# A change to a kernel

A Trainium2 kernel in raw Bass. Each change is traced through the code before it is run; then its result is given, and at the end why.

## The inputs

The reference program's inputs, by name, type and shape:

~~~text
x: float32 [6250, 512]
src: int32 [100000]
dst: int32 [100000]
L0_gnn_W1: float32 [512, 256]
L0_gnn_b1: float32 [256]
L0_gnn_W2: float32 [256, 512]
L0_gnn_b2: float32 [512]
L0_mix_kqv_w: float32 [512, 1536]
L0_mix_kqv_b: float32 [1536]
L0_mix_proj_w: float32 [512, 512]
L0_mix_proj_b: float32 [512]
L0_mix_n1_g: float32 [512]
L0_mix_n1_b: float32 [512]
L0_mix_n2_g: float32 [512]
L0_mix_n2_b: float32 [512]
L0_mix_mlp_w1: float32 [512, 512]
L0_mix_mlp_b1: float32 [512]
L0_mix_mlp_w2: float32 [512, 512]
L0_mix_mlp_b2: float32 [512]
L0_mix_w: float32 [256, 512]
L0_ffn_fc1_w: float32 [256, 512]
L0_ffn_fc1_b: float32 [256]
L0_ffn_fc2_w: float32 [256, 256]
L0_ffn_fc2_b: float32 [256]
~~~

## The kernel

This version passes the check below. Parts that the changes do not touch are left out, as marked.

~~~python
from contextlib import ExitStack
import numpy as np
import concourse.bass as bass
from concourse import mybir
F32, F32R, F16, BF16, I32 = (mybir.dt.float32, mybir.dt.float32r, mybir.dt.float16, mybir.dt.bfloat16,
                              mybir.dt.int32)
ALU, ACT = mybir.AluOpType, mybir.ActivationFunctionType
N, D, E = 6250, 512, 100000
P, NT = 125, 50
STEPS = NT // 2
HID, M, HL = 256, 256, 256
KC, KH = D // 128, HID // 128
RW = HID + 1
EDGE_ROWS, EDGE_COLS = P, E // P
COLS = 1024
PAIRS = E // 256 + NT
BP = 4
BATCHES = PAIRS // BP
RING = 3 * BP
# ... lines 20 to 45 left out
def pair_counts():
# ... lines 47 to 54 left out
    done = lambda v: start + sum(third[:v])
    assert done(len(third)) == PAIRS
    assert all(done(lag + u - 1) >= PAIRS - NT + 2 * u + 2 for u in range(STEPS))
    return turn, second, between, third, lag
def spread(count, parts):
# ... lines 60 to 71 stand in the diff
        self.j, self.s = u // 2, u % 2
        self.g = u + STEPS * max(0, phase - 1)
        self.n = self.g
        self.b, self.loads = self.n % 2, self.n // 2
def each_step(phase):
    return [Step(phase, u) for u in range(STEPS)]
def build_program(nc, d):
    ctx = ExitStack()
    with ctx:
# ... lines 81 to 85 left out
        def sem(name):
            counters.append(new_sem(name))
            return counters[-1]
# ... lines 89 to 92 left out
        ACC = sb("acc", NT * RW)
        STEP_WORDS, CONST_WORDS = 12736, 6600
        EDGE_WORDS, LATE_WORDS, ATT_WORDS = 2560, 2 * KC * (D + HID + M), 2 * KC * (2 * D + M)
        with ExitStack() as shared:
            WEIGHTS, STEP, CONST = (shared.enter_context(nc.sbuf_tensor("sb_" + name, [128, words], F32)) for name, words in (
# ... lines 98 to 102 left out
        XH, XL = sb("x_high", XT_WORDS), sb("x_low", XT_WORDS)
# ... lines 104 to 125 left out
        acc = ACC[:, :].rearrange("p (t f) -> p t f", f=RW)
# ... lines 127 to 151 left out
        gnn2_w, fc1e, fc2_w, hT3 = late(KH, D), late(2, HL), late(2, HL), late(2, KC, 2 * P)
# ... lines 153 to 161 left out
        ident = const(128)
        pmat = const(KH, D)
        b1_bc, bv_bc, bvp_bc, mb2_bc, b2_bc, fb2_bc = (
# ... lines 165 to 171 left out
        kqb, m1b, f1b, mean_w = const(2 * KC), const(KC), const(2), const(128)
# ... lines 173 to 177 left out
        stat6 = const(2, 6)
# ... lines 179 to 182 left out
        mvs, tiny, quiet, pool_tiny = const(2, 2), const(1), const(2), const(2)
        s1_ = carver(STEP)
        s1_(2, KC, 2 * P)
        xt = s1_(2, KC, 2 * P)
        xh, xl = (v[:, :].rearrange("p (s c r) -> p s c r", s=2, c=KC) for v in (XH, XL))
# ... lines 188 to 202 left out
        s3_ = carver(STEP)
        x3, y3, h3, gT3 = s3_(2, 2, D), s3_(2, 2, D), s3_(2, D), s3_(KC, 2 * P)
        z3 = x3
        z4 = [s3_(2, D) for _ in range(3)] + [v[:, s] for v in (x3, y3) for s in (0, 1)]
        z_of = lambda t: z4[SLOT[t.u]]
        accT, t4, xn4 = s3_(KH, 2 * P), s3_(D), s3_(D)
        ll, llT, gT4, dlt, quarter = s3_(HL), s3_(2, P), s3_(2, P), s3_(HL), s3_(HL)
        ve, rs, up, nm4, mv4 = s3_(2, 2), s3_(2, 2), s3_(2, 2), s3_(2, 2), s3_(2, 2, 2)
        nms = s3_(2)
        interp, fc1_t = (z4[h].rearrange("p a (b c) -> p (a b) c", c=HL) for h in (0, 1))
        bank = [ctx.enter_context(nc.psum_tensor(f"bank{i}", [128, 512], F32)) for i in range(6)]
# ... lines 214 to 219 stand in the diff
        table = nc.dram_tensor("hidden_rows", [N, HID], F32).ap()
        y_d = nc.dram_tensor("y_rows", [N, D], F32).ap()
        z_d = nc.dram_tensor("z_rows", [N, D], F32).ap()
# ... lines 223 to 225 left out
        all_engines = sem("phase_end")
        pair = lambda name: [sem(name + "0"), sem(name + "1")]
        e_in, c_in, proj_in, late_in, rows_in = (sem(n) for n in (
            "edges_in", "sort_consts_in", "proj_in", "late_in", "late_rows_in"))
        gnn_in, r_in, w_in, w2_in, v_in, iota_in = (new_sem(n) for n in (
            "r_weights_in", "norm_weights_in", "k_weights_in", "q_weights_in", "v_weights_in", "slot_numbers_in"))
# ... lines 232 to 238 stand in the diff
        split, k_mm, w_mm, w_ok, sq, ex, nx, v_mm, kpn_ok = (sem(n) for n in (
            "x_split", "kq_products", "kqw_products", "kqw_rows", "kq_squared", "exps",
            "square_sums", "v_products", "kp_scaled"))
        (h_rows, tr, h_t, feat, feat_c, r_up, r_ok, kadd, hk_mm, qn, qt, qtc,
         y_mm, y_read, zadd, z_ok, m_mm, hits, g_mm, g_add, x_high) = (sem(n) for n in (
# ... lines 244 to 246 left out
        r_high, r_low = sem("r_high_halves"), sem("r_low_halves")
        a_tr, a_t, a_mm = sem("acc_transposed"), sem("accT"), sem("w2_products")
        y_ok = pair("y_rows")
        with_b2, x1_ok, var_ok, rs_ok, llr, ll_tr, ll_t, f1, gl, f2, dl, xu, o_ok = (sem(n) for n in (
# ... lines 251 to 255 left out
        ev_fc = sem("fc_in")
        dve_self, pool_self = sem("dve_self"), sem("pool_self")
        dve_own = [sem(f"dve_own{i}") for i in range(4)]
# ... lines 259 to 268 left out
        def _(sp):
            def load_rows(t):
                sp.dma_start(x_in[0:P, t.b], x_d[:, t.u * 2:t.u * 2 + 2, :]).then_inc(x_ld[t.b], 16)
            def load_xt(t):
                sp.dma_start(xt[:, t.b].rearrange("p a b -> p (a b)"),
                             d["x_t"][:, t.u * (KC * 2 * P):(t.u + 1) * (KC * 2 * P)]).then_inc(xt_ld[t.b], 16)
# ... lines 275 to 284 left out
            for t, s in ((ident, "ident"), (iota_p, "iota_p"), (after_tile, "after_tile"), (part4, "part4")):
# ... lines 286 to 295 left out
            for t in each_step(1):
                sp.wait_ge(w_mm, t.g * 2 + 3)
# ... lines 298 to 305 left out
            for t in each_step(2):
                if t.u + 2 < STEPS:
                    sp.wait_ge(v_mm, t.u + 2)
                    load_xt(passes[t.n + 2])
                store_y(t)
            sp.wait_ge(v_mm, STEPS + 1)
# ... lines 312 to 321 left out
            def load_z(u):
                k = SLOT[u]
                if USE[u] > 0:
                    sp.wait_ge(o_st[k], 16 * USE[u] + 1)
                elif k < 3:
                    sp.wait_ge(ev("pe_fc1"), 1)
                else:
                    sp.wait_ge(zadd, STEPS + 1)
                    sp.wait_ge(h_rows, STEPS + 1)
                    z_stored(steps[STEPS - 2])
                    z_stored(steps[STEPS - 1])
                z_stored(steps[u])
                sp.dma_start(z4[k][0:P], rows(z_d)[:, u * 2:u * 2 + 2, :]).then_inc(z_ld[k], 16)
            def store_z(t):
                sp.wait_ge(z_ok, t.u + 2)
# ... lines 337 to 339 left out
            def late_io(v):
                a, b = v, v - LAG
                if 0 < a <= STEPS:
# ... lines 343 to 349 stand in the diff
                    load_xd(steps[a + 1].j, steps[a + 1].s)
                if a + 2 < STEPS:
                    sp.wait_ge(zadd, a + 2)
# ... lines 353 to 362 stand in the diff
                load_xd(0, s)
                load_yd(0, s)
            for t, s in ((mb2_bc, "L0_mix_mlp_b2"), (b2_bc, "L0_gnn_b2")):
# ... lines 366 to 370 left out
            for k in range(7):
                sp.wait_ge(o_st[k], 16 * SLOT.count(k) + 1)
        @block.gpsimd
        def _(pool):
            blank = float(np.array((KEY_BASE + BLANK_TILE) << (SRC_BITS + 7) | 127 << DST_BITS, np.int32).view(np.float32))
            def loads(done, pairs):
# ... lines 377 to 382 left out
            for odd, value in ((0, blank), (1, -blank)):
                pool.memset(keys[0].rearrange("p (h c) -> p h c", c=2)[:, :, odd], value).then_inc(ev("blanks"), 1)
# ... lines 385 to 391 left out
            def pool_seq(inst):
                pool_n[0] += 1
                inst.then_inc(pool_self, 1)
# ... lines 395 to 406 left out
            def low_halves(t):
                pool.wait_ge(r_high, t.u + 2)
                high, low = parted_h[t.b][0:P, :, 0:HID], parted_h[t.b][0:P, :, HID:2 * HID]
                pool.tensor_tensor(low, acc[0:P, t.u * 2:t.u * 2 + 2, 0:HID], high, ALU.subtract).then_inc(r_low, 1)
# ... lines 411 to 422 left out
            def gathers(end):
                for n in range(issued[0], min(end, PAIRS)):
                    if n == 0:
                        pool.wait_ge(w_mm, STEPS * 2 + 1)
                    if n >= RING:
                        pool.wait_ge(g_mm, n - RING + 2)
                    for h in (0, 1):
                        pool.indirect_dma_start(
                            out=ring[:, n % RING * 2 + h, 0:HID], out_offset=None, in_=table,
                            in_offset=bass.IndirectOffsetOnAxis(ap=row_of[:, n, h:h + 1], axis=0)
                            ).then_inc(gathered[n % RING], 16)
                issued[0] = max(issued[0], min(end, PAIRS))
# ... lines 435 to 462 stand in the diff
            pe.wait_ge(ev("consts"), 1)
            def mean(bk, raw, n):
# ... lines 465 to 472 left out
            mean(BA, gnn1_raw, HID).then_inc(made("gnn1_mean")[0], 1)
# ... lines 474 to 517 left out
            bias_row(BC, v_raw).then_inc(made("v_raw")[0], 1)
            means("q", q_raw, folded_q, vb_q, wt, (BG, BH[:, 0:M], BH[:, M:2 * M]))
            pe.wait_ge(*made("v_gained"))
            mean(BC, v_raw, D).then_inc(made("v_mean")[0], 1)
# ... lines 522 to 527 left out
            def k_products(t, m):
                if m == 0:
                    pe.wait_ge(split, t.n + 2)
                pe.wait_ge(sq, t.g * 2 + 1)
                product((BA, BE)[m][0:P, :], t, m, w1_parts, WK, D).then_inc(k_mm, 1)
                pe.wait_ge(w_ok, t.g * 2 + 1)
                pe.wait_ge(r_up, t.u * 2 + 1)
                product((BB, BF)[m][0:P, :], t, m, w1_parts, WR, HID + M).then_inc(w_mm, 1)
# ... lines 536 to 543 left out
            def sort_part(u):
# ... lines 545 to 549 left out
                elif u == SORTED + 2:
                    pe.wait_ge(ev("past"), 1)
                    pe.matmul(BH[:, 0:PAIRS], ones_h[0:NT, :], past[0:NT, :], start=True, stop=True).then_inc(ev("pe_tiles"), 1)
# ... lines 553 to 560 left out
            def phase1(t, last):
# ... lines 562 to 569 left out
                pe.wait_ge(x_ld[t.b], t.loads * 16 + 17)
# ... lines 571 to 598 left out
            def groups(count):
                for n in range(group_at[0], group_at[0] + count):
                    if n % BP == 0:
                        pe.wait_ge(hits, n // BP + 2)
                    pe.wait_ge(gathered[n % RING], 32 * (n // RING + 1))
                    if n >= 2:
                        pe.wait_ge(g_add, n)
                    for h in (0, 1):
                        bk, one_hot, row = (BE, BH)[n % 2], hit[n // BP % 2][:, n % BP * 2 + h, :], ring_h[:, n % RING * 2 + h]
                        if h == 0:
                            pe.matmul(bk[0:P, 0:RW], one_hot, row[:, LOW_AND_ONE], start=True, stop=False)
                        mm = pe.matmul(bk[0:P, 0:HID], one_hot, row[:, HIGH], start=False, stop=False)
                        if h == 1:
                            mm = pe.matmul(bk[0:P, 0:RW], one_hot, row[:, LOW_AND_ONE], start=False, stop=True)
                    mm.then_inc(g_mm, 1)
                group_at[0] += count
            def phase2(t, last):
                banks, counts = (BC, BD), spread(SECOND[t.u], 8)
                for m in (0, 1):
# ... lines 618 to 625 left out
                    if m == 1:
                        mm.then_inc(v_mm, 1)
# ... lines 628 to 680 left out
            pe.wait_ge(g_add, group_at[0] + 1)
# ... lines 682 to 689 left out
            def transposes(t):
                pe.wait_ge(h_rows, t.g + 2)
                pe.wait_ge(h_t, t.g * 2 + 1)
                for bk, cs in ((BF, (0, 1)), (BG, (2, 3))):
                    for i, c in enumerate(cs):
                        for m in (0, 1):
                            last = pe.transpose(bk[:, i * 250 + m * P:i * 250 + m * P + P],
                                                h3[0:P, m, c * 128:(c + 1) * 128], ident[0:P, 0:P])
                    last.then_inc(tr, 1)
            def features(t, i):
                bk = (BA, BB)[i]
                pe.wait_ge(h_t, t.g * 2 + 3)
                pe.wait_ge(feat_c, t.g * 2 + i + 1)
                if i == 1:
                    pe.wait_ge(dl, max(1, t.u - LAG + 1))
                for c in (2 * i, 2 * i + 1):
                    for k in range(KC):
                        last = pe.matmul(bk[:, (c % 2) * 250:(c % 2) * 250 + 2 * P],
                                         mlp1_w[:, k, c * 128:(c + 1) * 128], hT3[:, t.s, k, :],
                                         start=k == 0, stop=k == KC - 1)
                last.then_inc(feat, 1)
            def mlp2(t, i):
                pe.wait_ge(feat_c, t.u * 2 + i + 2)
                for m in (0, 1):
                    for k in (2 * i, 2 * i + 1):
                        mm = pe.matmul((BC, BD)[m][0:P, :], gT3[:, k, m * P:(m + 1) * P], mlp2_w[:, k, :],
                                       start=k == 0, stop=k == KC - 1)
                if i == 1:
                    mm.then_inc(m_mm, 1)
            def tail_weights():
                pe.wait_ge(ev_fc, 33)
                for i in range(2):
                    for k in range(i, i + 3):
                        mm = pe.matmul(BC[:, i * HL:(i + 1) * HL], interp[:, k, i * 128:(i + 1) * 128], fc1_t[:, k, :],
                                       start=k == i, stop=k == i + 2)
# ... lines 725 to 736 stand in the diff
                pe.wait_ge(a_t, t.u + 2)
                for m in (0, 1):
# ... lines 739 to 744 stand in the diff
                pe.wait_ge(z_ok, min(STEPS, t.u + LAG) + 1)
                for c in (0, 1):
                    mm = pe.transpose(BC[:, c * P:(c + 1) * P], ll[0:P, c * 128:(c + 1) * 128], ident[0:P, 0:P])
                mm.then_inc(ll_tr, 1)
            def fc1(t):
                pe.wait_ge(ll_t, t.u + 2)
# ... lines 751 to 762 stand in the diff
            steps = each_step(0)
            transposes(steps[0])
# ... lines 765 to 804 stand in the diff
            act.wait_ge(ev("consts"), 1)
            def stats(t):
                act.wait_ge(x_ld[t.b], t.loads * 16 + 17)
                act.wait_ge(st_sq, t.u + 1)
                for i in (0, 1):
                    act.activation(stat_junk[0:P, i], x_in[0:P, t.b, i], ACT.Copy,
                                   accum_out=sum_x[0:P, bass.ds(t.u * 2 + i, 1)]).then_inc(st_sum, 1)
                act.wait_ge(st_sum, t.u * 2 + 3)
                act.activation(nmean[0:P, bass.ds(t.u * 2, 2)], sum_x[0:P, bass.ds(t.u * 2, 2)], ACT.Copy,
                               scale=-1.0 / D).then_inc(st_mean, 1)
# ... lines 815 to 819 left out
            def copy_hT(t, dst):
                for i, bk in ((0, BF), (1, BG)):
                    act.wait_ge(tr, t.g * 2 + i + 2)
                    act.copy(dst[:, t.s, 2 * i:2 * i + 2, :].rearrange("p a b -> p (a b)"), bk[:, 0:500]).then_inc(h_t, 1)
            def exps(t, banks, used):
# ... lines 825 to 829 left out
                act.activation(nxd[0:P, :], hsq[0:P, :], ACT.Copy, scale=-0.5).then_inc(nx, 1)
                act.wait_ge(nx, t.g + 2)
                used(t)
                for m in (0, 1):
                    act.wait_ge(w_ok, t.g * 2 + m + 2)
                    act.activation(kp[0:P, m], kw[0:P, m], ACT.Exp, bias=nxd[0:P, m:m + 1]).then_inc(ex, 1)
            def next_step(t):
                return Step(t.phase, t.u + 1)
            def high_parts(t, used, value):
                act.wait_ge(xt_ld[t.b], t.loads * 16 + 17)
                act.wait_ge(used, value + 1)
                act.copy(xh[:, t.b].bitcast(F32R), xt[:, t.b]).then_inc(x_high, 1)
# ... lines 842 to 844 left out
            for t in each_step(1):
# ... lines 846 to 848 left out
                exps(t, (BA, BE), lambda t: act.wait_ge(kadd, t.u + 1))
# ... lines 850 to 855 left out
                act.activation(acc[0:P, t.u * 2:t.u * 2 + 2, 0:HID], rt[0:P], ACT.Relu).then_inc(r_ok, 1)
                act.wait_ge(r_st[t.b], 16 * (t.u // 2) + 1)
                act.activation(parted_h[t.b][0:P, :, 0:HID], rt[0:P], ACT.Relu).then_inc(r_high, 1)
                if 0 < t.u < STEPS - 1:
                    stats(next_step(t))
                if t.u == SORTED + 5:
                    act.wait_ge(ev("rows_listed"), 1)
                    for raw, off, n in ((v_raw, WV, D), (q_raw, WQ, D), (folded_q, WQW, M)):
                        mm = act.copy(w2_parts[:, 0, :, off:off + n].bitcast(F32R), raw)
                    mm.then_inc(ev("qv_high"), 1)
            def phase2(t, last):
                exps(t, (BA, BG), lambda t: act.wait_ge(qn, t.u + 1))
# ... lines 868 to 873 stand in the diff
            act.activation(tmp_a[0:P, :], mv[0:P, :, 1], ACT.Sqrt, bias=eps_c[0:P, 1:2]).then_inc(ev("a_s3"), 1)
            act.wait_ge(ev("v_s3"), 1)
            def norm_rows(t):
                act.wait_ge(y_ld[t.s], t.j * 16 + 17)
                act.wait_ge(tr, t.g * 2 + 1)
                for m in (0, 1):
                    last = act.activation(h3[0:P, m], y3[0:P, t.s, m], ACT.Identity,
                                          scale=s12[0:P, t.u * 2 + m:t.u * 2 + m + 1], bias=nm12[0:P, t.u * 2 + m:t.u * 2 + m + 1])
                last.then_inc(h_rows, 1)
            def gelus(t, i):
                act.wait_ge(feat, t.g * 2 + i + 2)
                for c in (2 * i, 2 * i + 1):
                    mm = act.activation(gT3[:, c, :], (BA, BB)[i][:, (c % 2) * 250:(c % 2) * 250 + 250], ACT.Gelu,
                                        bias=m1b[:, c:c + 1])
                mm.then_inc(feat_c, 1)
# ... lines 889 to 895 stand in the diff
                act.copy(llT.rearrange("p a b -> p (a b)"), BC[:, 0:2 * P]).then_inc(ll_t, 1)
            def tail_gelus(t):
# ... lines 898 to 917 stand in the diff
            norm_rows(steps[0])
            copy_hT(steps[0], hT3)
            for v in range(LAST):
                a, b = v, v - LAG
# ... lines 922 to 927 left out
                    gelus(steps[a], 0)
                if 0 <= b < STEPS:
# ... lines 930 to 947 stand in the diff
            n_self = [0]
            def seq(inst):
                n_self[0] += 1
                inst.then_inc(dve_self, 1)
                dve.wait_ge(dve_self, n_self[0] + 1)
# ... lines 953 to 974 left out
            def sort_op(inst):
                sort_n[0] += 1
                inst.then_inc(sort_ok, 1)
# ... lines 978 to 1031 left out
            def low_parts(t):
                dve.wait_ge(x_high, t.n + 2)
                dve.tensor_tensor(xl[:, t.b].bitcast(F32R), xt[:, t.b], xh[:, t.b], ALU.subtract).then_inc(split, 1)
# ... lines 1035 to 1106 left out
            class Chain:
                def __init__(self, s, per):
                    self.sem, self.per = s, per
                def start(self, t):
                    self.t, self.n = t, 0
                def __call__(self, inst):
                    self.n += 1
                    inst.then_inc(self.sem, 1)
                def wait(self):
# ... lines 1116 to 1138 stand in the diff
                    last_keys = sorted_keys.bitcast(I32).rearrange("p (q c) -> p q c", c=256)[:, :, 255]
                    ts(last_bits, last_keys, SRC_BITS + 7, ALU.logical_shift_right)
                    ts(last_tile, last_bits, float(KEY_BASE), ALU.subtract)
                    dve.tensor_tensor(within, last_tile.unsqueeze(2).to_broadcast([128, 4, NT]),
                                      iota_p[:, 0:NT].unsqueeze(1).to_broadcast([128, 4, NT]), ALU.is_le
# ... lines 1144 to 1149 left out
                elif u == SORTED + 1:
# ... lines 1151 to 1153 left out
                    dve.tensor_scalar(past[0:NT, :], iota_g[0:NT, :], end_g[0:NT, 0:1], None, ALU.is_ge).then_inc(ev("past"), 1)
# ... lines 1155 to 1177 left out
            for t in each_step(1):
# ... lines 1179 to 1185 left out
                for m in (0, 1):
                    kqw_rows(t, m, (BB, BF)[m][0:P, HID:HID + M], bkw_bc, m + 1)
                    dve.wait_ge(r_high, t.u + 1)
                    dve.scalar_tensor_tensor(out=rt[0:P, m], in0=(BB, BF)[m][0:P, 0:HID], scalar=s1[0:P, t.u * 2 + m:t.u * 2 + m + 1],
                                             in1=b1_bc[0:P, :], op0=ALU.mult, op1=ALU.add).then_inc(r_up, 1)
# ... lines 1191 to 1193 left out
                dve.tensor_tensor(kps[0:P], kps[0:P], kp[0:P], ALU.add).then_inc(kadd, 1)
# ... lines 1195 to 1203 left out
            def add_groups(count):
                for n in range(added[0], added[0] + count):
                    if n % BP == 0:
                        _, here = nc.values_load_multi_w_load_instructions(
                            pair_off[0:1, n:n + BP], engines=[mybir.EngineType.DVE], min_val=0, max_val=(NT - 1) * RW,
                            skip_runtime_bounds_check_because="the offsets are clamped where they are written")
                        offs.update(zip(range(n, n + BP), here))
                    dve.wait_ge(g_mm, n + 2)
                    if n > 0:
                        dve.wait_ge(g_add, n + 1)
                    dst = ACC[0:P, bass.ds(offs[n], RW)]
                    dve.tensor_tensor(dst, dst, (BE, BH)[n % 2][0:P, 0:RW], ALU.add).then_inc(g_add, 1)
                    if n % BP == BP - 1 and n // BP + 2 < BATCHES:
                        one_hots(n // BP + 2)
                added[0] += count
            dve.wait_ge(w_mm, STEPS * 2 + 1)
# ... lines 1220 to 1228 left out
            add_groups(TURN // 2)
            dve.wait_ge(ev("qv_high"), 1)
            for raw, off, n in ((v_raw, WV, D), (q_raw, WQ, D), (folded_q, WQW, M)):
                mm = dve.tensor_tensor(w2_parts[:, 1, :, off:off + n].bitcast(F32R), raw, w2_parts[:, 0, :, off:off + n],
                                       ALU.subtract)
# ... lines 1234 to 1240 stand in the diff
                own.wait()
                own(dve.tensor_scalar(tiny[0:1, 0:1], stat6[0:1, 0, 0:1], 1.0, None, ALU.mult))
                for m in (0, 1):
# ... lines 1244 to 1250 stand in the diff
            dve.wait_ge(ev("pe_kptv"), 1)
            for i, bk in ((0, BC), (1, BD)):
                dve.tensor_copy(kptv[:, 2 * i:2 * i + 2, :].rearrange("p a b -> p (a b)"), bk[:, :])
            dve.drain().then_inc(ev("kptv"), 1)
            q_rows(Step(2, 0))
# ... lines 1256 to 1260 left out
            def phase2(t, more, last):
                counts = spread(SECOND[t.u], 8)
# ... lines 1263 to 1267 left out
                own2.wait()
                own2(dve.tensor_scalar(den[0:P, :], den[0:P, :], 256.0 * EPS_ATTN, None, ALU.add))
                own2.wait()
                own2(dve.reciprocal(rden[0:P, :], den[0:P, :]))
                own2.wait()
                own2(dve.tensor_tensor(rden[0:P, :], rden[0:P, :], sinv12[0:P, bass.ds(t.u * 2, 2)], ALU.mult))
                own2.wait()
                dve.wait_ge(qt, t.u + 1)
                for m in (0, 1):
                    mm = dve.tensor_scalar(kpn[0:P, m], kp[0:P, m], rden[0:P, m:m + 1], None, ALU.mult)
                mm.then_inc(qn, 1)
# ... lines 1279 to 1287 stand in the diff
                dve.wait_ge(y_st[t.s], t.j * 16 + 1)
                for m, bk in enumerate((BC, BD)):
                    dve.wait_ge(y_mm, t.u * 2 + m + 2)
                    dve.scalar_tensor_tensor(out=y_out[0:P, t.s, m], in0=bk[0:P, :], scalar=s12[0:P, bass.ds(t.u * 2 + m, 1)],
                                             in1=bvp_bc[0:P, :], op0=ALU.mult, op1=ALU.add).then_inc(y_read, 1)
                    add_groups(counts[6 + m])
                dve.wait_ge(y_read, t.u * 2 + 3)
                row_stats(y_out[0:P, t.s], t, own2).then_inc(y_ok[t.s], 1)
# ... lines 1296 to 1312 left out
            own3, own4 = Chain(dve_own[2], 1), Chain(dve_own[3], 8)
            dve.wait_ge(rows_in, 7 * 16 + 1)
            seq(dve.tensor_scalar(fb2_bc[:, :], fb2_bc[:, :], 0.5, None, ALU.mult))
            def skip_rows(t):
# ... lines 1317 to 1319 left out
                dve.tensor_tensor(z3[0:P, t.s], x3[0:P, t.s], y3[0:P, t.s], ALU.add).then_inc(zadd, 1)
# ... lines 1321 to 1323 left out
            def z_rows(t):
                own3.wait()
                dve.wait_ge(m_mm, t.u + 2)
                for m, bk in ((0, BC), (1, BD)):
                    mm = dve.tensor_tensor(z3[0:P, t.s, m], z3[0:P, t.s, m], bk[0:P, :], ALU.add)
                mm.then_inc(z_ok, 1)
            def add_b2(t):
                dve.wait_ge(z_ld[SLOT[t.u]], 16 * USE[t.u] + 17)
                dve.wait_ge(g_add, PAIRS - NT + 2 * t.u + 2 + 1)
                z = z_of(t)
                for m in (0, 1):
                    mm = dve.scalar_tensor_tensor(out=z[0:P, m], in0=b2_bc[0:P, :], scalar=acc[0:P, t.u * 2 + m, HID:RW],
                                                  in1=z[0:P, m], op0=ALU.mult, op1=ALU.add)
                mm.then_inc(with_b2, 1)
# ... lines 1338 to 1354 stand in the diff
                    mm = dve.bn_aggr(mv4[0:P, t.s, m, :], stat6[0:P, m, :])
                own4(mm)
                own4.wait()
                dve.tensor_scalar(ve[0:P, t.s], mv4[0:P, t.s, :, 1], EPS1, None, ALU.add).then_inc(var_ok, 1)
            def ll_rows(t):
                z = z_of(t)
                dve.wait_ge(rs_ok, t.u + 2)
# ... lines 1362 to 1371 stand in the diff
                dve.wait_ge(ll_tr, t.u + 1)
                dve.scalar_tensor_tensor(out=ll[0:P], in0=cols[:, :, 0], scalar=nms[0:P, t.s:t.s + 1], in1=cols[:, :, 1],
                                         op0=ALU.add, op1=ALU.add).then_inc(llr, 1)
                dve.wait_ge(llr, t.u + 2)
                own4(dve.scalar_tensor_tensor(out=quarter[0:P], in0=ll[0:P], scalar=-0.25, in1=fb2_bc[0:P, :],
                                              op0=ALU.mult, op1=ALU.add))
# ... lines 1378 to 1389 stand in the diff
                    o = z_of(t)[0:P, m].rearrange("p (c m) -> p c m", m=2)
                    mm = dve.tensor_tensor(o, o, dlt[0:P].unsqueeze(2).to_broadcast([P, HL, 2]), ALU.add)
                mm.then_inc(o_ok, 1)
            steps = each_step(0)
# ... lines 1394 to 1414 stand in the diff
    "L0_mix_proj_b": (D,), "L0_mix_n1_g": (D,), "L0_mix_n1_b": (D,), "L0_mix_n2_g": (D,), "L0_mix_n2_b": (D,),
    "L0_mix_mlp_w1": (D, D), "L0_mix_mlp_b1": (D,), "L0_mix_mlp_w2": (D, D), "L0_mix_mlp_b2": (D,),
    "L0_ffn_fc1_b": (HL,), "L0_ffn_fc2_b": (HL,),
# ... lines 1418 to 1453 left out
~~~

## The check

Each version is built for the chip and then run in the instruction-level simulator with its race detector on. The run must end, and the outputs must be finite and agree with the reference within bounds. A version can fail by a data race, a semaphore race, a deadlock, NaN or inf, wrong values, a read of memory that it has not written, or a refusal by the build. The simulator fills memory that was never written with NaN and refuses most reads of bytes that still belong to an earlier tile.

## Change 1, to the kernel above

~~~diff
--- before.py
+++ after.py
@@ -60,12 +60,11 @@
     return [count * (i + 1) // parts - count * i // parts for i in range(parts)]
 TURN, SECOND, BETWEEN, THIRD, LAG = pair_counts()
 LAST = STEPS + LAG
-MORE_SLOTS = STEPS + 5 - LAG
+MORE_SLOTS = STEPS + 3 - LAG
 SLOT = [u % 3 if u < MORE_SLOTS else (3 + u - MORE_SLOTS) % 7 for u in range(STEPS)]
 USE = [SLOT[:u].count(SLOT[u]) for u in range(STEPS)]
-GATHERED = next(v for v in range(LAST) if TURN + sum(SECOND) + BETWEEN + sum(THIRD[:v]) + RING >= PAIRS)
-BY_POOL = GATHERED + 2 - LAG
-assert MORE_SLOTS >= 4 and BY_POOL > MORE_SLOTS
+IN_BANKS = STEPS - LAG + 1
+assert MORE_SLOTS >= 4 and IN_BANKS >= 1
 class Step:
     def __init__(self, phase, u):
         self.phase, self.u = phase, u
@@ -214,6 +213,14 @@
         BA, BB, BC, BD, BE, BF = bank
         turn_bank = ctx.enter_context(nc.psum_tensor("turn_bank", [128, COLS], F32))
         BG, BH = turn_bank[:, 0:512], turn_bank[:, 512:1024]
+        def x1_of(t, m):
+            if t.u < IN_BANKS:
+                return z_of(t)[0:P, m]
+            return ((BF, BG), (BA, BD))[t.u % 2][m][0:P, :]
+        def sums_bank(t):
+            return BF if t.u <= IN_BANKS else BB
+        def fc1_out(t):
+            return BD if t.u + LAG < STEPS else BC[:, 2 * P:4 * P]
         def rows(t):
             return t.rearrange("(p t) f -> p t f", t=NT)
         x_d, out_d = rows(d["x"]), rows(d["out"])
@@ -232,7 +239,6 @@
         x_ld, xt_ld, x3_ld, y_ld = (pair(n) for n in ("x_in", "xT_in", "x3_in", "y_in"))
         r_st, y_st, z_st = (pair(n) for n in ("r_stored", "y_stored", "z_stored"))
         z_ld, o_st = ([sem(f"{n}{k}") for k in range(7)] for n in ("z_in", "out_stored"))
-        pool_b2, pool_o, b2_rows = sem("z_with_b2_by_pool"), sem("out_rows_by_pool"), sem("b2_rows")
         gathered = [new_sem(f"gathered{k}") for k in range(RING)]
         st_sum, st_mean, st_sq, scaled = (sem(n) for n in ("stat_sums", "stat_means", "stat_squares", "row_scales"))
         sort_ok, sort_tr = sem("sort_exchanges"), sem("keys_transposed")
@@ -343,7 +349,10 @@
                     store_z(steps[a - 1])
                 if 0 <= b + 2 < MORE_SLOTS:
                     load_z(b + 2)
-                if MORE_SLOTS <= b + 4 < STEPS:
+                if v == STEPS:
+                    for u in range(MORE_SLOTS, b + 5):
+                        load_z(u)
+                elif v > STEPS and b + 4 < STEPS:
                     load_z(b + 4)
                 if 0 < a and a + 1 < STEPS:
                     z_stored(steps[a - 1])
@@ -353,10 +362,7 @@
                     sp.wait_ge(h_rows, a + 2)
                     load_yd(steps[a + 2].j, steps[a + 2].s)
                 if 0 <= b < STEPS:
-                    if b < BY_POOL:
-                        sp.wait_ge(o_ok, b + 2)
-                    else:
-                        sp.wait_ge(pool_o, b - BY_POOL + 2)
+                    sp.wait_ge(o_ok, b + 2)
                     sp.dma_start(out_d[:, b * 2:b * 2 + 2, :], z4[SLOT[b]][0:P]).then_inc(o_st[SLOT[b]], 16)
             steps = each_step(0)
             for s in (0, 1):
@@ -435,28 +441,12 @@
             def roots(t):
                 pool.wait_ge(var_ok, t.u + 2)
                 pool.tensor_tensor(rs[0:P, t.s], ve[0:P, t.s], neg_half[0:P, :], ALU.pow).then_inc(rs_ok, 1)
-            def out_rows(t):
-                pool.wait_ge(dl, t.u + 2)
-                pool.wait_ge(xu, t.u + 2)
-                for m in (0, 1):
-                    o = z_of(t)[0:P, m].rearrange("p (c m) -> p c m", m=2)
-                    mm = pool.tensor_tensor(o, o, dlt[0:P].unsqueeze(2).to_broadcast([P, HL, 2]), ALU.add)
-                mm.then_inc(pool_o, 1)
-            def add_b2(t):
-                pool.wait_ge(z_ld[SLOT[t.u]], 16 * USE[t.u] + 17)
-                pool.wait_ge(b2_rows, t.u - BY_POOL + 2)
-                z = z_of(t)[0:P]
-                pool.tensor_tensor(z, z, h3[0:P], ALU.add).then_inc(pool_b2, 1)
             steps = each_step(0)
             for v in range(LAST):
                 gathers(TURN + sum(SECOND) + BETWEEN + sum(THIRD[:v]) + RING)
                 b = v - LAG
                 if 0 <= b + 1 < STEPS:
                     roots(steps[b + 1])
-                if BY_POOL <= b < STEPS:
-                    out_rows(steps[b])
-                if BY_POOL <= b + 2 < STEPS:
-                    add_b2(steps[b + 2])
         @block.tensor
         def _(pe):
             pe.wait_ge(ev("counters_set"), 1)
@@ -725,12 +715,15 @@
                 mm.then_inc(ev("pe_fc1"), 1)
                 pe.wait_ge(ev("a_fc1"), 1)
             def acc_transposes(t):
-                pe.wait_ge(h_t, min(2 * STEPS, (t.u + LAG) * 2) + 1)
-                pe.wait_ge(x1_ok, t.u + 1)
+                if t.u <= IN_BANKS:
+                    pe.wait_ge(h_t, min(2 * STEPS, (t.u + LAG) * 2) + 1)
+                    pe.wait_ge(x1_ok, t.u + 1)
+                else:
+                    pe.wait_ge(dl, t.u - 1)
                 pe.wait_ge(g_add, PAIRS - NT + 2 * t.u + 2 + 1)
                 for c in range(KH):
                     for m in (0, 1):
-                        mm = pe.transpose(BF[:, c * 250 + m * P:c * 250 + (m + 1) * P],
+                        mm = pe.transpose(sums_bank(t)[:, c * 250 + m * P:c * 250 + (m + 1) * P],
                                           acc[0:P, t.u * 2 + m, c * 128:(c + 1) * 128], ident[0:P, 0:P])
                 mm.then_inc(a_tr, 1)
             def w2_products(t):
@@ -739,6 +732,24 @@
                     for c in range(KH):
                         mm = pe.matmul((BF, BG)[m][0:P, :], accT[:, c, m * P:(m + 1) * P], gnn2_w[:, c, :],
                                        start=c == 0, stop=c == KH - 1)
+                mm.then_inc(a_mm, 1)
+            def x1_opened(t, m):
+                pe.wait_ge(with_b2, t.u + 2)
+                if t.u >= IN_BANKS + 2:
+                    pe.wait_ge(xu, t.u)
+                    pe.wait_ge(llr, t.u)
+                else:
+                    pe.wait_ge(h_t, 2 * STEPS + 1)
+                    pe.wait_ge(x1_ok, IN_BANKS + 1)
+                    pe.wait_ge(feat_c, 2 * STEPS + 1)
+                    pe.wait_ge(z_ok, STEPS + 1)
+                pe.matmul(x1_of(t, m), ident[0:P, 0:P], z_of(t)[0:P, m], start=True, stop=False)
+            def x1_products(t):
+                pe.wait_ge(a_t, t.u + 2)
+                for m in (0, 1):
+                    for c in range(KH):
+                        mm = pe.matmul(x1_of(t, m), accT[:, c, m * P:(m + 1) * P], gnn2_w[:, c, :],
+                                       start=False, stop=c == KH - 1)
                 mm.then_inc(a_mm, 1)
             def ll_transposes(t):
                 pe.wait_ge(llr, t.u + 2)
@@ -751,12 +762,14 @@
                 pe.wait_ge(gl, t.u + 1)
                 for h in (0, 1):
                     for i in (0, 1):
-                        mm = pe.matmul(BD[:, h * P:(h + 1) * P], fc1e[:, i, h * 128:(h + 1) * 128], llT[:, i, :],
+                        mm = pe.matmul(fc1_out(t)[:, h * P:(h + 1) * P], fc1e[:, i, h * 128:(h + 1) * 128], llT[:, i, :],
                                        start=i == 0, stop=i == 1)
                 mm.then_inc(f1, 1)
             def fc2(t):
                 pe.wait_ge(gl, t.u + 2)
                 pe.wait_ge(dl, t.u + 1)
+                if t.u + LAG >= STEPS:
+                    pe.wait_ge(a_t, min(STEPS, t.u + 3) + 1)
                 for c in (0, 1):
                     mm = pe.matmul(BB[0:P, 0:HL], gT4[:, c, :], fc2_w[:, c, :], start=c == 0, stop=c == 1)
                 mm.then_inc(f2, 1)
@@ -765,40 +778,55 @@
             for v in range(LAST):
                 a, b = v, v - LAG
                 counts = spread(THIRD[v], 4)
-                if 0 <= b + 1 < STEPS and a < STEPS:
-                    acc_transposes(steps[b + 1])
                 if a < STEPS:
+                    if 0 <= b + 1:
+                        acc_transposes(steps[b + 1])
                     features(steps[a], 0)
                     groups(counts[0])
-                if 0 <= b + 1 < STEPS:
-                    w2_products(steps[b + 1])
-                if a >= STEPS:
-                    groups(counts[0] + counts[1])
-                if 0 <= b < STEPS:
-                    ll_transposes(steps[b])
-                if a < STEPS:
+                    if 0 <= b + 1:
+                        w2_products(steps[b + 1])
+                    if 0 <= b:
+                        ll_transposes(steps[b])
                     features(steps[a], 1)
-                if 0 <= b < STEPS:
-                    fc1(steps[b])
-                if a < STEPS:
+                    if 0 <= b:
+                        fc1(steps[b])
                     groups(counts[1])
                     pe.wait_ge(z_ok, a + 1)
                     if a == 2:
                         tail_weights()
-                    if b >= 0:
+                    if 0 <= b:
                         pe.wait_ge(gl, b + 2)
                     mlp2(steps[a], 0)
-                groups(counts[2])
-                if 0 <= b < STEPS:
+                    groups(counts[2])
+                    if 0 <= b:
+                        fc2(steps[b])
+                    mlp2(steps[a], 1)
+                    if a + 1 < STEPS:
+                        pe.wait_ge(x1_ok, max(0, b + 2) + 1)
+                        transposes(steps[a + 1])
+                    groups(counts[3])
+                    if a + 1 == STEPS:
+                        acc_transposes(steps[b + 2])
+                else:
+                    more = b + 2 < STEPS
+                    if a == STEPS:
+                        for m in (0, 1):
+                            x1_opened(steps[b + 1], m)
+                        x1_products(steps[b + 1])
+                    ll_transposes(steps[b])
+                    if more:
+                        acc_transposes(steps[b + 2])
+                        x1_opened(steps[b + 2], 0)
+                    groups(counts[0])
+                    fc1(steps[b])
+                    if more:
+                        x1_opened(steps[b + 2], 1)
+                    groups(counts[1])
                     fc2(steps[b])
-                if a < STEPS:
-                    mlp2(steps[a], 1)
-                if a + 1 < STEPS:
-                    pe.wait_ge(x1_ok, max(0, b + 2) + 1)
-                    transposes(steps[a + 1])
-                groups(counts[3])
-                if a + 1 >= STEPS and b + 2 < STEPS:
-                    acc_transposes(steps[b + 2])
+                    groups(counts[2])
+                    if more:
+                        x1_products(steps[b + 2])
+                    groups(counts[3])
         @block.scalar
         def _(act):
             act.wait_ge(ev("counters_set"), 1)
@@ -868,6 +896,10 @@
                 act.wait_ge(qt, t.u + 2)
                 act.wait_ge(y_mm, t.u * 2 + 1)
                 act.copy(qpT.rearrange("p a b -> p (a b)"), BF[:, 0:500]).then_inc(qtc, 1)
+                if t.u + 2 < STEPS:
+                    high_parts(Step(2, t.u + 2), v_mm, t.u + 1)
+            for u in (0, 1):
+                high_parts(Step(2, u), w_mm, STEPS * 2)
             for t in each_step(2):
                 phase2(t, t.u == STEPS - 1)
             phase_end(act, 1)
@@ -889,7 +921,7 @@
             def copy_accT(t):
                 act.wait_ge(a_tr, t.u + 2)
                 act.wait_ge(a_mm, t.u + 1)
-                act.copy(accT.rearrange("p a b -> p (a b)"), BF[:, 0:500]).then_inc(a_t, 1)
+                act.copy(accT.rearrange("p a b -> p (a b)"), sums_bank(t)[:, 0:500]).then_inc(a_t, 1)
             def copy_llT(t):
                 act.wait_ge(ll_tr, t.u + 2)
                 act.wait_ge(f1, t.u + 1)
@@ -898,20 +930,13 @@
                 act.wait_ge(f1, t.u + 2)
                 act.wait_ge(f2, t.u + 1)
                 for h in (0, 1):
-                    mm = act.activation(gT4[:, h, :], BD[:, h * P:(h + 1) * P], ACT.Gelu, bias=f1b[:, h:h + 1])
+                    mm = act.activation(gT4[:, h, :], fc1_out(t)[:, h * P:(h + 1) * P], ACT.Gelu, bias=f1b[:, h:h + 1])
                 mm.then_inc(gl, 1)
-            def counted_b2(t):
-                act.wait_ge(g_add, PAIRS - NT + 2 * t.u + 2 + 1)
-                act.wait_ge(tr, STEPS * 2 + 1)
-                act.wait_ge(pool_b2, t.u - BY_POOL + 1)
-                for m in (0, 1):
-                    mm = act.activation(h3[0:P, m], b2_bc[0:P, :], ACT.Copy, scale=acc[0:P, t.u * 2 + m, HID:RW])
-                mm.then_inc(b2_rows, 1)
             def scaled_rows(t):
                 act.wait_ge(llr, t.u + 2)
                 z = z_of(t)
                 for m in (0, 1):
-                    mm = act.activation(z[0:P, m], z[0:P, m], ACT.Identity, scale=up[0:P, t.s, m:m + 1],
+                    mm = act.activation(z[0:P, m], x1_of(t, m), ACT.Identity, scale=up[0:P, t.s, m:m + 1],
                                         bias=nm4[0:P, t.s, m:m + 1])
                 mm.then_inc(xu, 1)
             steps = each_step(0)
@@ -930,18 +955,21 @@
                     copy_llT(steps[b])
                 if a < STEPS:
                     gelus(steps[a], 1)
+                elif b + 2 < STEPS:
+                    copy_accT(steps[b + 2])
                 if 0 <= b < STEPS:
                     tail_gelus(steps[b])
+                if 0 <= b < IN_BANKS:
                     scaled_rows(steps[b])
                 if a == 2:
                     act.wait_ge(ev("pe_fc1"), 1)
                     act.activation(fc1e.rearrange("p a b -> p (a b)"), BC[:, :], ACT.Copy, scale=0.5).then_inc(ev("a_fc1"), 1)
                 if a + 1 < STEPS:
                     copy_hT(steps[a + 1], hT3)
-                elif b + 2 < STEPS:
+                elif a + 1 == STEPS:
                     copy_accT(steps[b + 2])
-                    if b + 2 >= BY_POOL:
-                        counted_b2(steps[b + 2])
+                if a >= STEPS and b + 1 < STEPS:
+                    scaled_rows(steps[b + 1])
         @block.vector
         def _(dve):
             dve.wait_ge(ev("counters_set"), 1)
@@ -1116,23 +1144,12 @@
                     dve.wait_ge(self.sem, self.t.u * self.per + self.n + 1)
             def next_step(t):
                 return Step(t.phase, t.u + 1)
-            def split_x(t, used, value, own):
-                dve.wait_ge(xt_ld[t.b], t.loads * 16 + 17)
-                dve.wait_ge(used, value + 1)
-                own(dve.tensor_copy(xh[:, t.b].bitcast(F32R), xt[:, t.b]))
-                own.wait()
-                dve.tensor_tensor(xl[:, t.b].bitcast(F32R), xt[:, t.b], xh[:, t.b], ALU.subtract).then_inc(split, 1)
             def kqw_rows(t, m, bk, row, ready):
                 dve.wait_ge(w_mm, t.g * 2 + ready + 1)
                 dve.wait_ge(ex, t.g * 2 + 1)
                 dve.scalar_tensor_tensor(out=kw[0:P, m], in0=bk, scalar=s12[0:P, t.u * 2 + m:t.u * 2 + m + 1],
                                          in1=row[0:P, :], op0=ALU.mult, op1=ALU.add).then_inc(w_ok, 1)
             own1 = Chain(dve_own[0], 1)
-            class Once:
-                def __call__(self, inst):
-                    seq(inst)
-                def wait(self):
-                    pass
             def rank_part(u):
                 if u == SORTED:
                     dve.wait_ge(sort_ok, sort_n[0] + 1)
@@ -1234,7 +1251,7 @@
             seq(mm)
             dve.drain().then_inc(ev("qv_split"), 1)
             for u in (0, 1):
-                split_x(Step(2, u), w_mm, STEPS * 2, Once())
+                low_parts(Step(2, u))
             def row_stats(rows_sb, t, own):
                 for m in (0, 1):
                     own(dve.bn_stats(stat6[0:P, m, :], rows_sb[:, m, :]))
@@ -1244,7 +1261,7 @@
                     own(dve.bn_aggr(mvs[0:P, m, :], stat6[0:P, m, :]))
                 own.wait()
                 return dve.tensor_copy(mv[0:P, bass.ds(t.u * 2, 2), :], mvs[0:P])
-            own2 = Chain(dve_own[1], 11)
+            own2 = Chain(dve_own[1], 10)
             def q_rows(t):
                 for m in (0, 1):
                     kqw_rows(t, m, BB[0:P, m * M:(m + 1) * M], bqw_bc, 2)
@@ -1279,9 +1296,7 @@
                 add_groups(counts[0] + counts[1])
                 add_groups(counts[2] + counts[3] + counts[4])
                 if more:
-                    split_x(Step(2, t.u + 2), v_mm, t.u + 1, own2)
-                else:
-                    own2(dve.memset(quiet[0:1, last:last + 1], 0.0))
+                    low_parts(Step(2, t.u + 2))
                 if not last:
                     q_rows(next_step(t))
                 add_groups(counts[5])
@@ -1338,17 +1353,15 @@
             def x1_rows(t):
                 own4.start(t)
                 z = z_of(t)
-                if t.u < BY_POOL:
+                dve.wait_ge(a_mm, t.u + 2)
+                if t.u < IN_BANKS:
                     dve.wait_ge(with_b2, t.u + 2)
-                else:
-                    dve.wait_ge(pool_b2, t.u - BY_POOL + 2)
-                dve.wait_ge(a_mm, t.u + 2)
-                for m in (0, 1):
-                    mm = dve.tensor_tensor(z[0:P, m], z[0:P, m], (BF, BG)[m][0:P, :], ALU.add)
-                mm.then_inc(x1_ok, 1)
-                dve.wait_ge(x1_ok, t.u + 2)
-                for m in (0, 1):
-                    own4(dve.bn_stats(stat6[0:P, m, :], z[0:P, m]))
+                    for m in (0, 1):
+                        mm = dve.tensor_tensor(z[0:P, m], z[0:P, m], (BF, BG)[m][0:P, :], ALU.add)
+                    mm.then_inc(x1_ok, 1)
+                    dve.wait_ge(x1_ok, t.u + 2)
+                for m in (0, 1):
+                    own4(dve.bn_stats(stat6[0:P, m, :], x1_of(t, m)))
                 own4.wait()
                 own4(dve.tensor_scalar(tiny[0:1, 0:1], stat6[0:1, 0, 0:1], 1.0, None, ALU.mult))
                 for m in (0, 1):
@@ -1362,10 +1375,10 @@
                 own4(dve.scalar_tensor_tensor(out=nm4[0:P, t.s], in0=mv4[0:P, t.s, :, 0], scalar=-1.0, in1=rs[0:P, t.s],
                                               op0=ALU.mult, op1=ALU.mult))
                 dve.tensor_scalar(up[0:P, t.s], rs[0:P, t.s], 1.0, None, ALU.add)
-                own4(dve.tensor_scalar(xn4[0:P], z[0:P, 1], rs[0:P, t.s, 1:2], None, ALU.mult))
+                own4(dve.tensor_scalar(xn4[0:P], x1_of(t, 1), rs[0:P, t.s, 1:2], None, ALU.mult))
                 own4.wait()
                 dve.tensor_scalar(nms[0:P, t.s:t.s + 1], nm4[0:P, t.s, 0:1], nm4[0:P, t.s, 1:2], 2.0, ALU.add, ALU.mult)
-                own4(dve.scalar_tensor_tensor(out=t4[0:P], in0=z[0:P, 0], scalar=rs[0:P, t.s, 0:1],
+                own4(dve.scalar_tensor_tensor(out=t4[0:P], in0=x1_of(t, 0), scalar=rs[0:P, t.s, 0:1],
                                               in1=xn4[0:P], op0=ALU.mult, op1=ALU.add))
                 own4.wait()
                 cols = t4[0:P].rearrange("p (c m) -> p c m", m=2)
@@ -1378,12 +1391,8 @@
                 own4.wait()
             def out_rows(t):
                 dve.wait_ge(f2, t.u + 2)
-                if t.u > BY_POOL:
-                    dve.wait_ge(pool_o, t.u - BY_POOL + 1)
                 dve.scalar_tensor_tensor(out=dlt[0:P], in0=BB[0:P, 0:HL], scalar=0.5, in1=quarter[0:P],
                                          op0=ALU.mult, op1=ALU.add).then_inc(dl, 1)
-                if t.u >= BY_POOL:
-                    return
                 dve.wait_ge(dl, t.u + 2)
                 dve.wait_ge(xu, t.u + 2)
                 for m in (0, 1):
@@ -1394,21 +1403,35 @@
             for v in range(LAST):
                 a, b = v, v - LAG
                 counts = spread(THIRD[v], 4)
-                if 0 <= b + 1 < min(STEPS, BY_POOL):
-                    add_b2(steps[b + 1])
                 if a < STEPS:
+                    if 0 <= b + 1:
+                        add_b2(steps[b + 1])
                     skip_rows(steps[a])
-                if 0 <= b + 1 < STEPS:
-                    x1_rows(steps[b + 1])
-                add_groups(counts[0] + counts[1])
-                if 0 <= b < STEPS:
+                    if 0 <= b + 1:
+                        x1_rows(steps[b + 1])
+                    add_groups(counts[0] + counts[1])
+                    if 0 <= b:
+                        out_rows(steps[b])
+                    if 0 <= b + 1:
+                        ll_rows(steps[b + 1])
+                    add_groups(counts[2])
+                    z_rows(steps[a])
+                    add_groups(counts[3])
+                else:
+                    if a == STEPS:
+                        add_b2(steps[b + 1])
+                        add_b2(steps[b + 2])
+                    if b + 1 < STEPS:
+                        x1_rows(steps[b + 1])
+                    if a > STEPS and b + 3 < STEPS:
+                        add_b2(steps[b + 3])
+                    add_groups(counts[0] + counts[1])
+                    if b + 1 < STEPS:
+                        ll_rows(steps[b + 1])
                     out_rows(steps[b])
-                if 0 <= b + 1 < STEPS:
-                    ll_rows(steps[b + 1])
-                add_groups(counts[2])
-                if a < STEPS:
-                    z_rows(steps[a])
-                add_groups(counts[3])
+                    if a == STEPS:
+                        add_b2(steps[b + 3])
+                    add_groups(counts[2] + counts[3])
 IN_SHAPES = {
     "x": (N, D), "src": (E,), "dst": (E,), "L0_gnn_W1": (D, HID), "L0_gnn_b1": (HID,), "L0_gnn_W2": (HID, D),
     "L0_gnn_b2": (D,), "L0_mix_kqv_w": (D, 3 * D), "L0_mix_kqv_b": (3 * D,), "L0_mix_proj_w": (D, D),
~~~

### Trace

1. The diff, in order.
- `MORE_SLOTS` 30-LAG becomes 28-LAG. `BY_POOL` goes and `IN_BANKS` = 26-LAG arrives. `SLOT`/`USE` follow.
- `x1_of`: from `IN_BANKS` on, x1 lives in (BF, BG) or (BA, BD) by parity. `sums_bank`: BF, then BB. `fc1_out`: BD, then BC[:, 250:500].
- Semaphores `pool_b2`, `pool_o`, `b2_rows` are removed.
- SP: two z loads at v = 25, then `b + 4`. Output stores wait on `o_ok`.
- Pool: `out_rows` and `add_b2` removed.
- PE: new waits in `acc_transposes`; new `x1_opened` and `x1_products`; `fc2` gains an `a_t` wait; the tail is reordered.
- ACT: `high_parts` in phase 2, `counted_b2` removed, `copy_accT` and `scaled_rows` moved.
- DVE: `split_x` becomes `low_parts`, `own2` 11 becomes 10, `x1_rows`/`ll_rows` read `x1_of`, and the third-phase loop is split into two branches.

2. Slots. At v = 25, b = 25-LAG. SP first loads b+2 = 27-LAG, the last below `MORE_SLOTS`. Then `range(MORE_SLOTS, b + 5)` gives 28-LAG and 29-LAG, in slots 3 and 4. At v = 26, b+4 = 30-LAG. No step is skipped or loaded twice. Slots 3 to 6 alias x3/y3; `load_z` waits `zadd` and `h_rows` at 26 and both final `z_stored`. When slot 0 comes back at u = M+4, the load is at b = M; its last user is at most M-1, stored one trip earlier. This closes by `sp.wait_ge(o_st[k], 16 * USE[u] + 1)`.

3. Phase 2 split. `high_parts` waits `xt_ld` and `v_mm >= u+2`, writes xh and raises `x_high`. `low_parts` waits `x_high >= t.n + 2` with n = 25+u, which follows phase 1's 25 increments. xt is reloaded after the `v_mm` of the step that consumed the split. The old `own2` call in `split_x`, or the memset replacing it, was one increment per step, so 11 to 10 agrees. Some of PE's phase 2 body is left out.

4. Does x1 pass through the banks legally? `x1_opened` multiplies identity by z with start=True, and the gnn2 products add with start=False in the same bank and quadrants. The Trainium skill's page "PSUM — Partial Sum Buffer" says the first matmul clears the bits and later ones accumulate, which suits this. The other matmuls in between go to BB, BC, BE and BH, or to the group's companion bank, so no other start lands in an open group there.

5. Reuse of the x1 banks. From `IN_BANKS + 2`, opening waits `xu >= u` and `llr >= u`, which are `scaled_rows(u-2)` and `ll_rows(u-2)`. Those are the last readers. Closed.

6. The first banked step. At the end of v = 24, PE runs `acc_transposes(steps[IN_BANKS])` into BF, since `t.u <= IN_BANKS`. ACT copies BF in `copy_accT` at the end of its trip. At v = 25 PE opens x1 for the same step. If 26-LAG is even, that open writes BF. Its waits are `with_b2`, `h_t`, `x1_ok`, `feat_c`, `z_ok`; none is `a_t`. With an even LAG, BF would be overwritten beside ACT's read. With an odd LAG the open goes to BA/BD, and `x1_products` waits `a_t` before BF is opened for the next step. LAG comes from `pair_counts`, whose body is left out, so this stays conditional.

7. Bank BB. `acc_transposes(b+2)` waits `dl >= b+1`, which is `out_rows(b-1)`, the reader of the previous fc2. `fc2(b)` then waits `a_t >= b+4`, the copy of b+2. ACT runs `copy_accT(b+2)` before `tail_gelus(b)`, so there is no cycle. BC: `fc1` waits `ll_t`; the next `ll_transposes` follows `fc2`'s `gl` wait. Closed.

8. Can the group counts hang? At v >= 25 `acc_transposes(b+2)` is issued before `groups(counts[0])` of that trip. It needs 390 + 2(v-LAG+2) + 2 = 396 + 2(v-LAG) groups from earlier trips. The printed assertion, with u = v+1-LAG, only promises 394 + 2(v-LAG). DVE's `add_b2(steps[b + 3])` at v > 25 precedes `add_groups` and wants 398 + 2(v-LAG). The old assertion `BY_POOL > MORE_SLOTS` gives GATHERED > 28. That bounds the count at v = 28 below 428, without settling whether `THIRD` has the slack. A hang is possible, and the deciding lines are left out.

9. DVE order in the tail. The main branch has `out_rows(steps[b])` and then `ll_rows(steps[b + 1])`. The tail branch has
`ll_rows(steps[b + 1])`
`out_rows(steps[b])`.
Which buffers pass between them? `ll_rows` ends with `own4(dve.scalar_tensor_tensor(out=quarter[0:P], in0=ll[0:P], scalar=-0.25, in1=fb2_bc...))`. `out_rows` computes `dlt` with `in0=BB[0:P, 0:HL], scalar=0.5, in1=quarter[0:P]`. `quarter` comes from `s3_(HL)`: one copy, with no index by step.

10. By hand. At v = 24, `out_rows(24-LAG)` reads its own quarter, and then `ll_rows(25-LAG)` writes quarter for 25-LAG. At v = 25, b = 25-LAG: `x1_rows(26-LAG)`, then `ll_rows(26-LAG)` overwrites quarter, and then `out_rows(25-LAG)` adds 0.5 times its own fc2 to the quarter of 26-LAG. At v = 26 the same happens with 26-LAG and 27-LAG. On the last trip b = 24, `b + 1 < STEPS` is false, so step 24 reads its own quarter. Steps 25-LAG to 23 are wrong.

11. Could something order it safely? Both are on DVE in program order, and `own4.wait()` at the end of `ll_rows` guarantees that the new quarter has landed before `out_rows`. There is no race to report, only stable wrong data. The term is -0.25 times ll, a low-pass sum of normalised rows, plus half the fc2 bias. Another row's value in its place is an error of ordinary size, copied into both columns of each pair. The neighbouring `ll` buffer is safe through `ll_tr >= u + 1`, because the transposes of b come first on PE. `nm4`, `up` and `rs` are indexed by t.s, so b and b+1 do not collide in them.

12. Other waits that the new order touches. `x1_rows(b+1)` at v = 26 needs `x1_products`, issued at the end of PE's v = 25 after `fc2(b-1)`; that needs only `dl` from an older step. `scaled_rows(b+1)` waits `llr`, and `out_rows(b)` waits `xu >= b+2`, which was scaled one trip earlier. The order itself adds no cycle.

13. Weighing. The quarter overwrite is certain on every schedule that gets through the tail and yields finite wrong rows. The BF overlap needs an even LAG, and the hang needs `THIRD` without slack; both would be met before the output comparison, but neither is established by printed lines. The forecast is finite values that disagree with the reference.

Verdict before the run: it gives wrong values (chance of passing: 4 in 100).

### Result

The version failed with a data race.

~~~text
RaceCondition: Single-core race (core 0)
WRITE(sb_step) without proper synchronization with prior op READ(sb_step) which is DVE instruction #2193, but this WRITE is only synchronized with DVE instructions through #2191.
Prior Instruction I-22443 : DVE TensorTensor out=[dt.float32@sb_step_set+6632:[[12736, 125], [1, 512]]] in=[dt.float32@sb_step_set+6632:[[12736, 125], [1, 512]], dt.float32@sb_step_set+11488:[[12736, 125], [1, 256], [0, 2]]] op=AluOpType.add  update:S[s_out_rows]++1
Current Instruction I-22445 : DVE TensorScalarPtr wait:S[s_fc2]>=26 out=[dt.float32@sb_step_set+11488:[[12736, 125], [1, 256]]] in=[dt.float32@bank1_set:[[512, 125], [1, 256]], 0.5, dt.float32@sb_step_set+11744:[[12736, 125], [1, 256]]] op0=AluOpType.mult reverse0=False op1=AluOpType.add reverse1=False apply_transpose=False is_tensor_scalar_addr=False is_scalar_tensor_tensor=True is_tensor_tensor_scan=False negate_second_output=False  update:S[s_delta]++1
~~~

## Trying a fix

The current instruction waits `fc2>=26`, so it is the `dlt` write of `out_rows(steps[24])`. The prior one, DVE #2193, reads `dlt` at +11488 in the m = 1 add of `out_rows(steps[23])`. The wait on `dl` covers only #2191, the older `dlt` write. The change put `ll_rows(steps[b + 1])` before `out_rows(steps[b])`. On the last trip `b + 1 < STEPS` is false, so no `own4.wait()` stands between the two calls. The same order lets the single `quarter` (+11744) be overwritten before its reader, as steps 9 and 10 hold; step 11's claim of no race misses `dlt`. A repair must deal with both buffers. Restoring `out_rows` before `ll_rows` in the tail does so; another wait alone would leave `quarter` wrong.

~~~diff
--- before.py
+++ after.py
@@ -1427,7 +1427,7 @@
                         add_b2(steps[b + 3])
                     add_groups(counts[0] + counts[1])
+                    out_rows(steps[b])
                     if b + 1 < STEPS:
                         ll_rows(steps[b + 1])
-                    out_rows(steps[b])
                     if a == STEPS:
                         add_b2(steps[b + 3])
~~~

The waits of `ll_rows(steps[24])` now follow `out_rows(steps[23])`, ordering `dlt` and the `o_ok` increments, and each `quarter` is read before its overwrite. `fc2(b)` needs `gl`, `a_t` and the openings of b + 2. These need `scaled_rows(b)` but not `ll_rows(b + 1)`, so no cycle appears. The `own4` total stays 8 per step. The failing run reached step 24, which weighs against a hang or BF race. Output comparison remains the main unknown. Chance of passing: 88 in 100.

The patched version passed the check.

The run confirms that, in the simulator, the swap removes the race and gives outputs within bounds; the patched version was not run on a chip. The patch cures both orders: `ll_rows(steps[24])` brings its waits between the last two `out_rows`, and each `quarter` is read before it is overwritten. It gives up the tail's new order, in which `ll_rows(steps[b + 1])` could run before `fc2(steps[b])` had finished. The banked x1 stays.

## Why change 1 failed

The deciding rule is that a single-copy buffer that a compute instruction reads may be written again by a later compute instruction only after a wait or an explicit drain that covers its last read, on the same engine too.

Before the change, for steps below `BY_POOL`, the `own4.wait()` calls of `ll_rows(steps[b + 1])` came after `out_rows(steps[b])` and covered the read of `dlt`. From `BY_POOL` on, Pool made that read, and DVE waited on `pool_o` before a later `dlt` write.

That this same-engine write needs proper synchronization with the prior read is the message's rule. For the chip, the Trainium skill says VectorE is strict FIFO but that its DRAIN is no visibility fence; it measures read-after-write, not this write-after-read, so harm from the race is unclear. The `quarter` overwrite is a separate fault under another rule: a value must be read before the next step's value takes its place. It would give wrong values on a chip by plain program order.

The trace in hindsight. Step 11 went wrong: "There is no race to report". It tested `quarter`, for which `own4.wait()` holds, and did not ask who orders the single `dlt` between two calls of `out_rows`. Step 10 had even written that on the last trip "`b + 1 < STEPS` is false"; the same line removes the `own4` waits between `out_rows(23)` and `out_rows(24)`. The wait on `f2` does not replace them, since `fc2` waits `gl`, `dl` and `a_t`, not `o_ok`.

Step 12 also errs in two details. It says that `fc2(b-1)` "needs only `dl`", but `fc2` waits `gl` and, in the tail, `a_t` as well. At v = 25, where b is still below `IN_BANKS`, ACT runs `scaled_rows(steps[b])` in the same trip and not one trip earlier. Neither detail makes a cycle, and the failing run got through the tail to step 24.

The `quarter` overwrite of steps 9 and 10 is real by the code, though no run shows its values; the patched version removes it. Step 13 ranked it first because it was certain, but the race stops the run before any output is compared. The conditional doubts of steps 6 and 8 touch code that the patched version keeps: neither the BF overlap nor the hang appeared in its run.

To carry over. When a loop on one engine is reordered, list for each single-copy buffer the completion waits between its last read and its next write, and repeat this for the last trip, where guarded calls that carried those waits drop out.
